# A change to a kernel

A Trainium2 kernel in Tile for eight cores. Each change is traced through the code before it is run; then its result is given, and at the end why.

## The reference

~~~python
import numpy as np
import jax
import jax.numpy as jnp
def _softmax(x, axis=-1):
    return jax.nn.softmax(x, axis=axis)
def _gelu(x):
    return jax.nn.gelu(x, approximate=True)
def _silu(x):
    return jax.nn.silu(x)
def _sigmoid(x):
    return jax.nn.sigmoid(x)
def _layernorm(x, axis=-1, eps=1e-05):
    m = jnp.mean(x, axis=axis, keepdims=True)
    v = jnp.var(x, axis=axis, keepdims=True)
    return (x - m) / jnp.sqrt(v + eps)
def _scatter_add(tgt, idx, src, axis=0):
    return tgt.at[idx].add(src)
def _segment_sum(src, seg, n):
    return jax.ops.segment_sum(src, seg, n)
kernel_name = 'mk_xattn_ffn_d1_seqx_r2_340537'
def setup_float32(seed: int=0):
    np.random.seed(seed)
    _w = jnp.asarray
    def _rec_inputs():
        import jax
        import jax.numpy as jnp
        _rk = jax.random.key(0)
        x = -0.000125 + 0.9999 * jax.random.normal(jax.random.fold_in(_rk, 1), (8, 512, 2048), jnp.float32)
        _lenS = 512 - jax.random.randint(jax.random.fold_in(_rk, 7), (8,), 0, max(1, 512 // 4) + 1, jnp.int32)
        _lenS2 = 512 - jax.random.randint(jax.random.fold_in(_rk, 8), (8,), 0, max(1, 512 // 4) + 1, jnp.int32)
        _ctx_4096P = jax.random.normal(jax.random.fold_in(_rk, 11), (8, 16, 2048), jnp.float32)
        _ctx_4096c = jax.random.dirichlet(jax.random.fold_in(_rk, 511), 0.3 * jnp.ones((16,), jnp.float32), (8, 512))
        _ctx_4096t = jnp.einsum('bsk,bkd->bsd', _ctx_4096c, _ctx_4096P)
        _ctx_4096t = _ctx_4096t * jax.lax.rsqrt(jnp.mean(jnp.square(_ctx_4096t)) + 1e-12) * 0.953939
        ctx_4096 = -1.52775e-05 + 0.999936 * (_ctx_4096t + 0.3 * jax.random.normal(jax.random.fold_in(_rk, 611), (8, 512, 2048), jnp.float32))
        return (x, ctx_4096)
    x, ctx_4096 = _rec_inputs()
    def _L0_xattn_setup():
        import jax, jax.numpy as jnp
        import numpy as np
        H = 8
        C = 2
        def _autocorrelation(Q, K, V):
            B, L, D = Q.shape
            d = D // H
            q = Q.reshape(B, L, H, d).transpose(0, 2, 1, 3)
            k = K.reshape(B, L, H, d).transpose(0, 2, 1, 3)
            v = V.reshape(B, L, H, d).transpose(0, 2, 1, 3)
            qf = jnp.fft.fft(q, axis=2)
            kf = jnp.fft.fft(k, axis=2)
            corr = jnp.fft.ifft(qf * jnp.conj(kf), axis=2).real
            topk = int(C * np.log(L))
            w, idx = jax.lax.top_k(corr.transpose(0, 1, 3, 2), topk)
            w = jax.nn.softmax(w, axis=-1)
            pos = jnp.arange(L)[:, None]
            out = jnp.zeros_like(v)
            for i in range(topk):
                g = jnp.minimum(idx[:, :, None, :, i] + pos, L - 1)
                out = out + w[:, :, None, :, i] * jnp.take_along_axis(v, g, axis=2)
            return out.transpose(0, 2, 1, 3).reshape(B, L, D)
        key = jax.random.key(0)
        k1, k2, k3 = jax.random.split(key, 3)
        B, L, D = (16, 256, 2048)
        Q = jax.random.normal(k1, (B, L, D), dtype=jnp.float32)
        K = jax.random.normal(k2, (B, L, D), dtype=jnp.float32)
        V = jax.random.normal(k3, (B, L, D), dtype=jnp.float32)
        return {'Q': Q, 'K': K, 'V': V}
    _L0_xattn_all = _L0_xattn_setup()
    _L0_xattn_in = {k: v for k, v in _L0_xattn_all.items() if k in ()}
    del _L0_xattn_all
    def _L0_ffn_setup():
        import jax, jax.numpy as jnp
        import numpy as np
        key = jax.random.key(0)
        k = jax.random.split(key, 6)
        x = jax.random.normal(k[0], (4, 1024, 2048), jnp.float32)
        W = jax.random.normal(k[1], (2048, 2048), jnp.float32) * 0.02
        bias = jax.random.normal(k[2], (2048,), jnp.float32) * 0.02
        A = jax.random.normal(k[3], (16, 16, 2048), jnp.float32) * 0.02
        Bf = jax.random.normal(k[4], (16, 2048, 16), jnp.float32) * 0.02
        coeffs = jax.random.uniform(k[5], (16,), jnp.float32)
        scales = jnp.full((16,), 0.5, jnp.float32)
        return {'x': x, 'W': W, 'bias': bias, 'A': A, 'Bf': Bf, 'coeffs': coeffs, 'scales': scales}
    _L0_ffn_all = _L0_ffn_setup()
    _L0_ffn_in = {k: v for k, v in _L0_ffn_all.items() if k in ('W', 'bias', 'A', 'Bf', 'coeffs', 'scales')}
    del _L0_ffn_all
    return {'x': x, 'ctx_4096': ctx_4096, 'L0_ffn_W': _L0_ffn_in['W'], 'L0_ffn_bias': _L0_ffn_in['bias'], 'L0_ffn_A': _L0_ffn_in['A'], 'L0_ffn_Bf': _L0_ffn_in['Bf'], 'L0_ffn_coeffs': _L0_ffn_in['coeffs'], 'L0_ffn_scales': _L0_ffn_in['scales']}
def reference_float32(x, ctx_4096, L0_ffn_W, L0_ffn_bias, L0_ffn_A, L0_ffn_Bf, L0_ffn_coeffs, L0_ffn_scales):
    import jax
    import jax.numpy as jnp
    def _L0_xattn_ref(Q, K, V):
        import jax, jax.numpy as jnp
        import numpy as np
        H = 8
        C = 2
        def _autocorrelation(Q, K, V):
            B, L, D = Q.shape
            d = D // H
            q = Q.reshape(B, L, H, d).transpose(0, 2, 1, 3)
            k = K.reshape(B, L, H, d).transpose(0, 2, 1, 3)
            v = V.reshape(B, L, H, d).transpose(0, 2, 1, 3)
            qf = jnp.fft.fft(q, axis=2)
            kf = jnp.fft.fft(k, axis=2)
            corr = jnp.fft.ifft(qf * jnp.conj(kf), axis=2).real
            topk = int(C * np.log(L))
            w, idx = jax.lax.top_k(corr.transpose(0, 1, 3, 2), topk)
            w = jax.nn.softmax(w, axis=-1)
            pos = jnp.arange(L)[:, None]
            out = jnp.zeros_like(v)
            for i in range(topk):
                g = jnp.minimum(idx[:, :, None, :, i] + pos, L - 1)
                out = out + w[:, :, None, :, i] * jnp.take_along_axis(v, g, axis=2)
            return out.transpose(0, 2, 1, 3).reshape(B, L, D)
        return _autocorrelation(Q, K, V)
    def _L0_ffn_ref(x, W, bias, A, Bf, coeffs, scales):
        import jax, jax.numpy as jnp
        import numpy as np
        out = jnp.einsum('bsd,od->bso', x, W) + bias
        xa = jnp.einsum('bsd,erd->ebsr', x, A)
        w = coeffs * scales
        upd = jnp.einsum('ebsr,eor,e->bso', xa, Bf, w)
        return out + upd
    x = x + _L0_xattn_ref(_layernorm(x, axis=-1), ctx_4096, ctx_4096)
    x = x + _L0_ffn_ref(_layernorm(x, axis=-1), L0_ffn_W, L0_ffn_bias, L0_ffn_A, L0_ffn_Bf, L0_ffn_coeffs, L0_ffn_scales)
    return x
_drawn_inputs = setup_float32
def setup_float32(seed=0):
    import zlib
    import numpy as np
    out = dict(_drawn_inputs(seed))
    spreads = {'L0_ffn_scales': (0.5, 0.6)}
    factors = {'L0_ffn_bias': 4.778, 'L0_ffn_coeffs': 2.712}
    for name, (base, spread) in spreads.items():
        noise = np.random.default_rng([zlib.crc32(name.encode()), seed]).standard_normal(out[name].shape)
        drawn = base * np.exp(spread * noise) if base else spread * noise
        out[name] = jnp.asarray(drawn.astype(out[name].dtype))
    for name, factor in factors.items():
        out[name] = (out[name] * factor).astype(out[name].dtype)
    return out
def setup_inputs():
    return {k: jnp.asarray(v).astype(jnp.bfloat16) for k, v in setup_float32(0).items()}
def reference(**inputs):
    out = reference_float32(**{k: v.astype(jnp.float32) for k, v in inputs.items()})
    return jax.tree.map(lambda v: v.astype(jnp.bfloat16), out)
~~~

## The kernel

This version passes the check below.

~~~python
import numpy as np
import concourse.bass as bass
import concourse.tile as tile
from concourse import mybir
from concourse.libnrt import (
    PhysicalAddress,
    get_dma_mask_from_physical,
    logical_to_physical_core_id,
)
BF = mybir.dt.bfloat16
FH = mybir.dt.float16
F32 = mybir.dt.float32
OP = mybir.AluOpType
ACT = mybir.ActivationFunctionType
ENG = mybir.EngineType
GROUPS = [list(range(8))]
P = 128
CORES = ("core_a", "core_b", "hbm")
def input_shard_spec():
    return {
        "x": (CORES, None, None),
        "ctx_4096": (CORES, None, None),
        "L0_ffn_W": (CORES, None),
        "L0_ffn_Bf": (None, CORES, None),
    }
def _bases():
    s = 1 / np.sqrt(512.0)
    ks = np.concatenate([[256], np.arange(1, 256)])[None, :]
    cyc, odd = 2 * np.pi * ks / 512, 2 * np.pi * (2 * np.arange(256)[None, :] + 1) / 1024
    j = np.arange(256)[:, None]
    h = np.where(j == 0, 0.5, 1.0)
    FC, FS, NC, NS = (s * f(w * (j - 255.5)) for w in (cyc, odd) for f in (np.cos, np.sin))
    KC, KS, KN, KM = (s * f(w * j) * h for w in (cyc, odd) for f in (np.cos, np.sin))
    FC[:, 0] = 0
    KS[:, 0] = 0
    dc = np.zeros((256, 128))
    dc[:, 0] = h[:, 0] / 1024
    last = np.zeros((128, 128))
    last[0, 0] = 0.5
    wr = np.where(ks.T == 256, 1.0, 2.0)
    t = np.arange(256)[None, :] + 0.5
    IC, IS = wr * np.cos(cyc.T * t), -wr * np.sin(cyc.T * t)
    IC[0] = 0
    HC, HS = np.cos(odd.T * t), -np.sin(odd.T * t)
    fold = lambda m: m.reshape(2, 128, -1).transpose(1, 0, 2).reshape(128, -1)
    fwd = np.concatenate([fold(m) for m in (FC, FS, KC, KS, dc)] + [last] + [fold(m) for m in (KN, KM, NC, NS)], 1)
    inv = np.concatenate([fold(m) for m in (IC, IS, IC / 2, IS / 2, HC, HS)], 1)
    eye = np.eye(128)
    eyes = np.concatenate([eye, eye, eye, -eye, eye[::-1]], 1)
    return (a.astype(np.float16) for a in (fwd, inv, eyes))
def kernel(tc, ins, outs):
    nc = tc.nc
    x, ctx = ins["x"], ins["ctx_4096"]
    W, A, Bf = ins["L0_ffn_W"], ins["L0_ffn_A"], ins["L0_ffn_Bf"]
    out = outs[0]
    fwd_np, inv_np, eyes_np = _bases()
    fwd_d = nc.inline_tensor(fwd_np, name="fwd_basis")
    inv_d = nc.inline_tensor(inv_np, name="inv_basis")
    eyes_d = nc.inline_tensor(eyes_np, name="eyes")
    NFW = fwd_np.shape[1]
    land = nc.dram_tensor("land", [3, 7, P * 1024], BF)
    from contextlib import ExitStack
    with ExitStack() as es:
        pool = lambda name, bufs=1, **k: es.enter_context(tc.sbuf_pool(name=name, bufs=bufs, **k))
        const = pool("const")
        keep = pool("keep")
        small = pool("small", 4)
        mids = ExitStack()
        mpool = lambda name, bufs: mids.enter_context(tc.sbuf_pool(name=name, bufs=bufs))
        mid, dbl, tri, quad = mpool("mid", 1), mpool("dbl", 2), mpool("tri", 3), mpool("quad", 4)
        ps = es.enter_context(tc.psum_pool(name="ps", bufs=2))
        xt = keep.tile([P, 4, 2048], BF, name="xt")
        x2 = xt[:].bitcast(FH)
        wall = keep.tile([P, 8, 16, 256], FH, name="wall")
        wmine = keep.tile([P, 16, 256], FH, name="wmine")
        fwd = const.tile([P, NFW], FH, name="fwd")
        inv = const.tile([P, 6, 2, 256], FH, name="inv")
        eyes = const.tile([P, 640], FH, name="eyes")
        vl = const.tile([P, 2048], BF, name="vl")
        eyeb = const.tile([P, P], BF, name="eyeb")
        bt = const.tile([P, 2, 256], FH, name="bt")
        eps = const.tile([P, 1], F32, name="eps")
        junk = const.tile([P, 1], F32, name="junk")
        avg = const.tile([P, P], FH, name="avg")
        xi = const.tile([P, 2], mybir.dt.int32, name="xi")
        ki = const.tile([P, 2, 4], mybir.dt.int32, name="ki")
        ones = const.tile([1, P], FH, name="ones")
        mv1 = const.tile([P, 4, 2], F32, name="mv1")
        rs1 = const.tile([P, 4], F32, name="rs1")
        wa = wall[:, 0:2].rearrange("p a j o -> p (a j o)").bitcast(BF).rearrange("p (i d) -> p i d", i=4)
        mrow = wall[:, 3, 0, :]
        jk = wall[:, 2, 0:8].rearrange("p j o -> p (j o)")
        tt, ts = nc.vector.tensor_tensor, nc.vector.tensor_scalar
        at = bass.IndirectOffsetOnAxis
        order, first_order = ExitStack(), ExitStack()
        order.enter_context(tc.manual_schedule(engines={ENG.PE, ENG.Activation, ENG.DVE}))
        first_order.enter_context(tc.manual_schedule(engines={ENG.Pool, ENG.SP}))
        nc.vector.memset(eps[:], 1e-5)
        nc.vector.memset(avg[:], -1 / 2048.0)
        nc.vector.memset(ones[:], 1.0)
        nc.scalar.activation(junk[:], eps[:], ACT.Sqrt)
        nc.gpsimd.iota(xi[:], pattern=[[-P, 2]], base=511, channel_multiplier=-1)
        for j in range(2):
            nc.sync.dma_start(out=xt[:, j, :], in_=x[0, j * P : (j + 1) * P, :])
            last_x = nc.gpsimd.indirect_dma_start(out=xt[:, 2 + j, :], out_offset=None, in_=x[0], in_offset=at(ap=xi[:, j : j + 1], axis=0))
        nc.gpsimd.iota(ki[:], pattern=[[-P * 4, 2], [1, 4]], base=1020, channel_multiplier=-4)
        kts = []
        def load_ctx(c):
            kt = dbl.tile([P, 4, 512], BF, name="kt")
            first = nc.sync.dma_start(out=kt[:, 0:2, :], in_=ctx[0, 255:511, c * 512 : (c + 1) * 512].rearrange("(j p) f -> p j f", p=P))
            for j in range(2):
                nc.gpsimd.indirect_dma_start(
                    out=kt[:, 2 + j, :],
                    out_offset=None,
                    in_=ctx[0].rearrange("r (c f) -> (r c) f", c=4),
                    in_offset=at(ap=ki[:, j, c : c + 1], axis=0),
                )
            nc.sync.dma_start(out=vl[:, c * 512 : (c + 1) * 512], in_=ctx[0, 511, c * 512 : (c + 1) * 512].partition_broadcast(P))
            kts.append(kt)
            return first
        load_ctx(0)
        nc.gpsimd.dma_start(out=fwd[:, 0:2432], in_=fwd_d[:, 0:2432])
        nc.gpsimd.dma_start(out=inv[:, 0:2], in_=inv_d[:, 0:1024].rearrange("p (m t f) -> p m t f", m=2, t=2))
        tc.add_manual_dep(
            load_ctx(1).ins,
            last_x.ins.name,
            mybir.DependencyInfo(mybir.DependencyClass.Sync, mybir.DependencyReason.DATA),
            reason="x first",
        )
        nc.gpsimd.dma_start(out=fwd[:, 2432:NFW], in_=fwd_d[:, 2432:NFW])
        bfl = wall[:, 3, 2:4, :].bitcast(BF)
        cw = small.tile([P, 2, 2], BF, name="cw", bufs=1)
        wv = small.tile([P, 2], F32, name="wv", bufs=1)
        def load_weights():
            nc.sync.dma_start(out=eyes[:], in_=eyes_d[:, :])
            nc.sync.dma_start(out=wa[:, 0:2, :], in_=W[:, :].rearrange("(h p) d -> p h d", p=P))
            for h in range(2):
                nc.sync.dma_start(
                    out=bfl[:, h, :].rearrange("p (e r) -> p e r", e=16),
                    in_=Bf[:, h * P : (h + 1) * P, :].rearrange("e o r -> o e r"),
                )
                for i, nm in enumerate(("L0_ffn_coeffs", "L0_ffn_scales")):
                    src = ins[nm][h * 8 : (h + 1) * 8].unsqueeze(1).unsqueeze(2).to_broadcast([8, 16, 1])
                    nc.sync.dma_start(out=cw[:, h, i : i + 1], in_=src)
            nc.sync.dma_start(out=wa[:, 2:4, :], in_=A[:, :, :].rearrange("e r d -> (e r) d").rearrange("(h p) d -> p h d", p=P))
            nc.sync.dma_start(out=inv[:, 2:6], in_=inv_d[:, 1024:3072].rearrange("p (m t f) -> p m t f", m=4, t=2))
        FC, FS, KC, KS, KN, KM, NC, NS = range(8)
        fb = lambda m, t, f: fwd[:, m * 512 + (m >= 4) * 384 + t * 256 + f * P :][:, 0:P]
        IC, IS, GC, GS, HC, HS = range(6)
        vl2 = vl[:].bitcast(FH)
        def dft(dst, m, src, extra=(), tag="a"):
            for f in range(2):
                out = ps.tile([P, 512], F32, name="dftps", tag=tag, bufs=4 if tag == "a" else 2)
                mms = [(fb(m, t, f), src[:, t, :]) for t in range(2)] + (list(extra) if f == 0 else [])
                for i, (a, b) in enumerate(mms):
                    nc.tensor.matmul(out[:], lhsT=a, rhs=b, start=(i == 0), stop=(i == len(mms) - 1))
                nc.scalar.copy(dst[:, f, :], out[:])
        KF, K, QF, Q, S = ([None] * 4 for _ in range(5))
        def k_fold(c, eng, parts=range(3)):
            cs = slice(c * 512, (c + 1) * 512)
            kt = kts[c]
            if 0 in parts:
                KF[c] = dbl.tile([P, 2, 512], FH, name="ke"), kt[:, 0:2, :].bitcast(FH)
            ke, ko = KF[c]
            if 0 in parts:
                eng.tensor_tensor(out=ke[:], in0=kt[:, 0:2, :], in1=kt[:, 2:4, :], op=OP.add)
            if 1 in parts:
                eng.tensor_tensor(out=ko, in0=kt[:, 0:2, :], in1=kt[:, 2:4, :], op=OP.subtract)
            if 2 in parts:
                eng.tensor_tensor(out=ke[:], in0=ke[:], in1=vl2[:, cs].unsqueeze(1).to_broadcast([P, 2, 512]), op=OP.subtract)
        def k_cyc(c, parts=(0, 1)):
            ke, ko = KF[c]
            if 0 in parts:
                K[c] = tri.tile([P, 4, 512], FH, name="kc"), tri.tile([P, 4, 512], FH, name="ks")
                dft(K[c][0][:, 0:2], KC, ke)
            if 1 in parts:
                const_part = [(fwd[:, 2048 + t * P : 2176 + t * P], ke[:, t, :]) for t in range(2)]
                const_part.append((fwd[0:1, 2304:2432], vl2[0:1, c * 512 : (c + 1) * 512]))
                dft(K[c][1][:, 0:2], KS, ko, const_part)
        def k_odd(c):
            (ke, ko), (kc, ks) = KF[c], K[c]
            dft(kc[:, 2:4], KN, ke)
            dft(ks[:, 2:4], KM, ko)
        def q_norm(c, later=False):
            cs = slice(c * 512, (c + 1) * 512)
            xn = dbl.tile([P, 4, 512], FH, name="xn")
            QF[c] = dbl.tile([P, 2, 512], FH, name="qe"), xn
            def tile(j):
                ts(out=xn[:, j, :], in0=xt[:, j, cs], scalar1=mv1[:, j, 0:1], scalar2=rs1[:, j : j + 1], op0=OP.subtract, op1=OP.mult)
            parts = [lambda j=j: tile(j) for j in range(4)]
            if later:
                return parts
            for f in parts:
                f()
        def q_pair(c):
            qe, xn = QF[c]
            tt(out=qe[:], in0=xn[:, 0:2, :], in1=xn[:, 2:4, :], op=OP.add)
            tt(out=xn[:, 0:2, :], in0=xn[:, 0:2, :], in1=xn[:, 2:4, :], op=OP.subtract)
        def q_dft(c):
            qe, qo = QF[c]
            Q[c] = qc, qs = mid.tile([P, 2, 512], FH, name="qc"), mid.tile([P, 2, 512], FH, name="qs")
            dft(qc[:], FC, qe)
            dft(qs[:], FS, qo[:, 0:2, :])
        def cross(c, meanwhile=()):
            (qc, qs), (kc, ks) = Q[c], K[c]
            S[c] = s = mid.tile([P, 2, 2, 512], FH, name="S")
            tt(out=s[:, 0], in0=qc[:], in1=kc[:, 0:2], op=OP.mult)
            for f in meanwhile[:2]:
                f()
            tt(out=s[:, 1], in0=qs[:], in1=kc[:, 0:2], op=OP.mult)
            for f in meanwhile[2:]:
                f()
            tt(out=qc[:], in0=qc[:], in1=ks[:, 0:2], op=OP.mult)
            tt(out=qs[:], in0=qs[:], in1=ks[:, 0:2], op=OP.mult)
            tt(out=s[:, 1], in0=qc[:], in1=s[:, 1], op=OP.subtract)
            tt(out=s[:, 0], in0=s[:, 0], in1=qs[:], op=OP.add)
        scs, eos = {}, {}
        def corr(c, ct):
            cp = ps.tile([P, 2, 256], F32, name="cp", tag="corr")
            for m in range(2):
                for f in range(2):
                    nc.tensor.matmul(cp[:, m, :], lhsT=S[c][:, m, f, ct * P : (ct + 1) * P], rhs=inv[:, IC + m, f, :], start=(f == 0), stop=(f == 1))
            eo = dbl.tile([P, 2, 256], F32, name="eo")
            nc.scalar.copy(eo[:], cp[:])
            eos[c, ct] = eo
        def corr_sum(c, ct, eng=nc.gpsimd):
            eo = eos[c, ct]
            sc = quad.tile([P, 2, 257], F32, name="sc")
            scs[c, ct] = sc
            flat = sc[:].rearrange("p a b -> p (a b)")
            pool_tt = eng.tensor_tensor
            pool_tt(out=flat[:, 1:256], in0=eo[:, 0, 0:255], in1=eo[:, 1, 0:255], op=OP.add)
            pool_tt(out=flat[:, 257:512], in0=eo[:, 0, 1:256], in1=eo[:, 1, 1:256], op=OP.subtract)
            pool_tt(out=flat[:, 512:513], in0=eo[:, 0, 255:256], in1=eo[:, 1, 255:256], op=OP.add)
            pool_tt(out=flat[:, 0:1], in0=eo[:, 0, 0:1], in1=eo[:, 1, 0:1], op=OP.subtract)
        wns = {}
        def top(c, cts):
            ws = []
            for ct in cts:
                m8, n8 = small.tile([P, 8], F32, name="m8"), small.tile([P, 8], F32, name="n8")
                nm = small.tile([P, 2], F32, name="nm")
                ex = quad.tile([P, 2, 256], FH, name="ex")
                rest = dbl.tile([P, 2, 256], F32, name="rest")
                wns[c, ct] = ex, nm
                ws.append((scs[c, ct][:, :, 0:256], m8, n8, nm, ex, rest))
            for cp, m8, n8, nm, ex, rest in ws:
                nc.vector.max(out=m8[:], in_=cp)
            for cp, m8, n8, nm, ex, rest in ws:
                ts(out=nm[:, 0:1], in0=m8[:, 0:1], scalar1=-1.0, scalar2=None, op0=OP.mult)
                nc.scalar.activation(ex[:], cp, ACT.Exp, bias=nm[:, 0:1], scale=1.0)
            for cp, m8, n8, nm, ex, rest in ws:
                nc.vector.match_replace(out=rest[:], in_to_replace=m8[:], in_values=cp, imm_value=-3.0e38)
            for cp, m8, n8, nm, ex, rest in ws:
                nc.vector.max(out=n8[:], in_=rest[:])
            for cp, m8, n8, nm, ex, rest in ws:
                nc.vector.scalar_tensor_tensor(out=ex[:], in0=cp, scalar=n8[:, 3:4], in1=ex[:], op0=OP.is_ge, op1=OP.mult, accum_out=nm[:, 1:2])
            for cp, m8, n8, nm, ex, rest in ws:
                nc.vector.reciprocal(nm[:, 1:2], nm[:, 1:2])
        def top_scale(c, ct, eng=None):
            ex, nm = wns[c, ct]
            if eng:
                eng.tensor_scalar(out=ex[:], in0=ex[:], scalar1=nm[:, 1:2], scalar2=None, op0=OP.mult)
            else:
                nc.scalar.mul(ex[:], ex[:], nm[:, 1:2])
        WF = [None] * 4
        def w_fold(c, ct):
            if ct == 0:
                WF[c] = mid.tile([P, 4, 512], FH, name="wf")
            wn = wns[c, ct][0]
            wp = ps.tile([P, 4, P], F32, name="wp", tag="corr")
            for t in range(2):
                o2 = wp[:, 2 * t : 2 * t + 2, :]
                for h in range(2):
                    nc.tensor.matmul(o2, lhsT=wn[:, h, t * P : (t + 1) * P], rhs=eyes[:, h * 256 : (h + 1) * 256], start=(h == 0), stop=(h == 1))
            nc.scalar.copy(WF[c][:, :, ct * P : (ct + 1) * P], wp[:])
        WS = [None] * 4
        def w_dft(c, parts=range(4)):
            wfr = WF[c][:].rearrange("p (t e) c -> p e t c", e=2)
            if 0 in parts:
                new = (lambda nm: mid.tile([P, 4, 512], FH, name=nm)) if c < 3 else (lambda nm: dbl.tile([P, 4, 512], FH, name="xn"))
                WS[c] = new("wc"), new("ws")
            wc, ws = WS[c]
            other = "a" if c < 3 else "conv"
            for i in parts:
                cs = slice(i // 2 * 2, i // 2 * 2 + 2)
                dft((wc, ws)[i % 2][:, cs], (FC, FS, NC, NS)[i], wfr[:, i % 2], tag=other if i % 2 else "a")
        PR = [None] * 4
        def conv_mul(c):
            (kc, ks), (wc, ws) = K[c], WS[c]
            pr = mid.tile([P, 4, 512], FH, name="pr")[:] if c < 3 else mid.tile([P, 2, 2, 512], FH, name="S")[:].rearrange("p a b f -> p (a b) f")
            PR[c] = pr, kc
            for h in (slice(0, 4),) if c < 3 else (slice(0, 2), slice(2, 4)):
                tt(out=pr[:, h], in0=kc[:, h], in1=wc[:, h], op=OP.mult)
                tt(out=kc[:, h], in0=kc[:, h], in1=ws[:, h], op=OP.mult)
                tt(out=wc[:, h], in0=ks[:, h], in1=wc[:, h], op=OP.mult)
                tt(out=ws[:, h], in0=ks[:, h], in1=ws[:, h], op=OP.mult)
                tt(out=kc[:, h], in0=kc[:, h], in1=wc[:, h], op=OP.subtract)
                tt(out=pr[:, h], in0=pr[:, h], in1=ws[:, h], op=OP.add)
        cvs, evs, uvs = {}, {}, {}
        def conv(c, i):
            t, o = divmod(i, 2)
            re, im = PR[c]
            cv = cvs[c, i] = ps.tile([P, 512], F32, name="cv", tag="conv")
            g, h = ((GC, re), (HS, im)) if o == 0 else ((HC, re), (GS, im))
            mms = [(inv[:, m, f, t * P : (t + 1) * P], src[:, f + (2 if m >= HC else 0), :]) for m, src in (g, h) for f in range(2)]
            if o == 0:
                mms.insert(0, (ones[:], K[c][1][0:1, 0, :]))
            for k, (a, b) in enumerate(mms):
                nc.tensor.matmul(cv[:], lhsT=a, rhs=b, start=(k == 0), stop=(k == len(mms) - 1))
        def conv_out(c, i, eng=None):
            t, o = divmod(i, 2)
            if o == 0:
                evs[c, t] = mid.tile([P, 2, 512], FH, name="ev")
            ev = evs[c, t]
            nc.scalar.copy(ev[:, o, :], cvs[c, i][:])
            if o == 1:
                eng = eng or nc.gpsimd
                uv = uvs[c, t] = mid.tile([P, 2, 512], FH, name="uv")
                eng.tensor_tensor(out=uv[:, 0, :], in0=ev[:, 0, :], in1=ev[:, 1, :], op=OP.add)
                eng.tensor_tensor(out=uv[:, 1, :], in0=ev[:, 0, :], in1=ev[:, 1, :], op=OP.subtract)
        def residual(c, t, eng):
            both = slice(t, t + 3, 2)
            cs = slice(c * 512, (c + 1) * 512)
            eng.tensor_tensor(out=x2[:, both, cs], in0=uvs[c, t][:], in1=xt[:, both, cs], op=OP.add)
        def w_small():
            for g in range(2):
                pt = ps.tile([P, 2, P], BF, name="pt", tag="conv")
                for h in range(2):
                    nc.tensor.transpose(pt[:, h, :], bfl[:, h, g * P : (g + 1) * P], eyeb[:])
                nc.scalar.mul(bt[:, g, :].rearrange("p (h q) -> p h q", h=2), pt[:], wv[:, g : g + 1])
        def w_eff(j):
            pw = ps.tile([P, 2, 256], F32, name="pw", tag="conv")
            for k in range(2):
                ds = slice((j + k) * P, (j + k + 1) * P)
                for g in range(2):
                    nc.tensor.matmul(pw[:, k, :], lhsT=wa[:, 2 + g, ds], rhs=bt[:, g, :], start=(g == 0), stop=False)
                for h in range(2):
                    nc.tensor.matmul(pw[:, k, h * P : (h + 1) * P], lhsT=wa[:, h, ds], rhs=eyes[:, 0:P], start=False, stop=(h == 1))
            nc.scalar.copy(wmine[:, j : j + 2, :], pw[:])
        def w_centre():
            pm = ps.tile([P, 256], F32, name="pm", tag="conv")
            for j in range(16):
                nc.tensor.matmul(pm[:], lhsT=avg[:], rhs=wmine[:, j, :], start=(j == 0), stop=(j == 15))
            return lambda: nc.scalar.copy(mrow, pm[:])
        def w_subtract(j, eng):
            eng.tensor_tensor(out=wmine[:, j : j + 4, :], in0=wmine[:, j : j + 4, :], in1=mrow.unsqueeze(1).to_broadcast([P, 4, 256]), op=OP.add)
        gathers = ExitStack()
        def w_gather():
            cc = gathers.enter_context(tc.collective(replica_groups=GROUPS, shared_outs=[wall[:]], sems=1))
            inc = cc.remote_dma_broadcast_einops(
                wall[:].rearrange("p r j o -> p r (j o)"),
                wmine[:].rearrange("p j o -> p (j o)"),
                remote_sem=cc.sems[0],
                repeat="R p f -> S p R f",
            )
            return lambda: cc.wait_inc(cc.sems[0], inc, acquire=[wall[:]])
        xT = lambda l: wmine[:, (l % 2) * 8 : (l % 2) * 8 + 8, :].rearrange("p a (b q) -> p (a b) q", b=2)
        def transp(l, j0, n):
            tp = ps.tile([P, n, P], FH, name="tp", tag="corr")
            for j in range(n):
                nc.tensor.transpose(tp[:, j, :], x2[:, l, (j0 + j) * P : (j0 + j + 1) * P], eyes[:, 0:P])
            nc.scalar.copy(xT(l)[:, j0 : j0 + n, :], tp[:])
        new_fp = lambda n=1024: [ps.tile([P, 512], F32, name="fp", tag="a", bufs=4) for _ in range(-(-n // 512))]
        def unflip(l):
            for c in range(4):
                cs = slice(c * 512, (c + 1) * 512)
                fl = ps.tile([P, 512], F32, name="fl", tag=("conv", "corr")[c % 2])
                nc.tensor.matmul(fl[:], lhsT=eyes[:, 512:640], rhs=x2[:, l, cs], start=True, stop=True)
                nc.scalar.copy(x2[:, l, cs], fl[:])
        def ffn(fp, l, o0, js, n=1024):
            w = min(n, 512)
            for o in range(0, n, 512):
                r = (o0 + o) // 256
                for j in js:
                    nc.tensor.matmul(
                        fp[o // 512][:, 0:w].rearrange("p (r o) -> p r o", o=256),
                        lhsT=xT(l)[:, j, :],
                        rhs=wall[:, r : r + w // 256, j, :],
                        start=(j == 0),
                        stop=(j == 15),
                    )
        def double_last(c, eng=None):
            cs = slice(c * 512, (c + 1) * 512)
            if eng:
                eng.tensor_scalar(out=vl2[:, cs], in0=vl[:, cs], scalar1=2.0, scalar2=None, op0=OP.mult)
            else:
                nc.scalar.mul(vl2[:, cs], vl[:, cs], 2.0)
        double_last(0)
        sm = small.tile([P, 2], F32, name="sm")
        nc.scalar.activation(jk, xt[:, 2, :], ACT.Square, accum_out=sm[:, 1:2])
        nc.scalar.activation(jk, xt[:, 2, :], ACT.Identity, accum_out=sm[:, 0:1])
        load_weights()
        for j in (0, 1, 3):
            st = small.tile([P, 4, 6], F32, name="st")
            for c in range(4):
                nc.vector.bn_stats(out=st[:, c, :], in_=xt[:, j, c * 512 : (c + 1) * 512])
            nc.vector.bn_aggr(out=mv1[:, j, :], in_=st[:])
        ts(out=sm[:], in0=sm[:], scalar1=1 / 2048.0, scalar2=None, op0=OP.mult)
        nc.vector.tensor_copy(mv1[:, 2, 0:1], sm[:, 0:1])
        tt(out=mv1[:, 2, 1:2], in0=sm[:, 0:1], in1=sm[:, 0:1], op=OP.mult)
        tt(out=mv1[:, 2, 1:2], in0=sm[:, 1:2], in1=mv1[:, 2, 1:2], op=OP.subtract)
        nc.scalar.activation(rs1[:], mv1[:, :, 1], ACT.Sqrt, bias=eps[:], scale=1.0)
        nc.scalar.activation(junk[:], eps[:], ACT.Exp)
        for part in (0, 2, 1):
            k_fold(0, nc.gpsimd, [part])
        nc.vector.reciprocal(rs1[:], rs1[:])
        q_norm(0)
        q_pair(0)
        warm = ps.tile([P, 512], F32, name="warm", tag="conv")
        for i in range(32):
            nc.tensor.matmul(warm[:], lhsT=avg[:], rhs=xt[:, i // 12, (i % 4) * 512 : (i % 4 + 1) * 512], start=True, stop=True)
        k_cyc(0, [0])
        q_dft(0)
        k_cyc(0, [1])
        double_last(1)
        k_fold(1, nc.gpsimd)
        cross(0, q_norm(1, True))
        q_pair(1)
        k_odd(0)
        corr(0, 0)
        corr_sum(0, 0, nc.vector)
        corr(0, 1)
        corr_sum(0, 1)
        load_ctx(2)
        nc.vector.tensor_copy(eyeb[:], eyes[:, 0:P])
        tt(out=wv[:], in0=cw[:, :, 0], in1=cw[:, :, 1], op=OP.mult)
        q_dft(1)
        top(0, (0, 1))
        k_cyc(1)
        corr(0, 2)
        corr_sum(0, 2)
        corr(0, 3)
        corr_sum(0, 3)
        def two(f, c, i, *a):
            f(c, i, *a)
            f(c, i + 1, *a)
        w_small()
        k_odd(1)
        double_last(2, nc.vector)
        k_fold(2, nc.gpsimd)
        for j in range(0, 10, 2):
            w_eff(j)
        two(top_scale, 0, 0, nc.vector)
        for j in range(10, 16, 2):
            w_eff(j)
        cross(1)
        two(corr, 1, 0)
        two(corr_sum, 1, 0)
        load_ctx(3)
        q_norm(2)
        q_pair(2)
        top(0, (2, 3))
        two(w_fold, 0, 0)
        q_dft(2)
        two(corr, 1, 2)
        two(corr_sum, 1, 2)
        mean_out = w_centre()
        top(1, (0, 1))
        double_last(3)
        two(top_scale, 0, 2)
        mean_out()
        for j in range(0, 16, 4):
            w_subtract(j, nc.vector if j < 8 else nc.gpsimd)
        gathered = w_gather()
        k_fold(3, nc.gpsimd)
        k_cyc(2)
        two(w_fold, 0, 2)
        w_dft(0)
        two(top_scale, 1, 0)
        two(w_fold, 1, 0)
        cross(2)
        two(corr, 2, 0)
        two(corr_sum, 2, 0)
        q_norm(3)
        q_pair(3)
        k_odd(2)
        conv_mul(0)
        two(conv, 0, 0)
        two(conv_out, 0, 0)
        top(1, (2, 3))
        q_dft(3)
        two(corr, 2, 2)
        two(corr_sum, 2, 2)
        residual(0, 0, nc.gpsimd)
        two(conv, 0, 2)
        top(2, (0, 1))
        two(top_scale, 1, 2)
        k_cyc(3)
        two(w_fold, 1, 2)
        two(conv_out, 0, 2)
        residual(0, 1, nc.gpsimd)
        two(top_scale, 2, 0)
        w_dft(1, [0, 1])
        cross(3)
        top(2, (2, 3))
        w_dft(1, [2, 3])
        gathered()
        gathers.close()
        fps = [new_fp()]
        transp(0, 0, 4)
        two(w_fold, 2, 0)
        two(corr, 3, 0)
        two(corr_sum, 3, 0)
        two(top_scale, 2, 2)
        ffn(fps[0], 0, 0, range(4))
        k_odd(3)
        two(corr, 3, 2)
        two(corr_sum, 3, 2)
        two(w_fold, 2, 2)
        conv_mul(1)
        top(3, (0, 1))
        two(conv, 1, 0)
        two(conv_out, 1, 0)
        residual(1, 0, nc.gpsimd)
        w_dft(2, [0])
        top(3, (2, 3))
        w_dft(2, [1, 2, 3])
        two(top_scale, 3, 0, nc.vector)
        two(top_scale, 3, 2, nc.vector)
        two(conv, 1, 2)
        two(conv_out, 1, 2)
        residual(1, 1, nc.gpsimd)
        conv_mul(2)
        two(w_fold, 3, 0)
        two(w_fold, 3, 2)
        w_dft(3)
        transp(0, 4, 4)
        two(conv, 2, 0)
        two(conv_out, 2, 0)
        nc.scalar.activation(junk[:], wns[3, 3][1][:, 1:2], ACT.Sqrt)
        ffn(fps[0], 0, 0, range(4, 8))
        residual(2, 0, nc.gpsimd)
        conv_mul(3)
        two(conv, 2, 2)
        first_order.close()
        bias = vl
        nc.sync.dma_start(out=bias[:], in_=ins["L0_ffn_bias"][:].partition_broadcast(P))
        stats = {}
        def rstd2(l, cs):
            if l not in stats:
                stats[l] = small.tile([P, 4, 6], F32, name="st2"), small.tile([P, 4], F32, name="mv2")
            st, mv = stats[l]
            for c in cs:
                nc.vector.bn_stats(out=st[:, c, :], in_=x2[:, l, c * 512 : (c + 1) * 512])
            if 3 in cs:
                nc.vector.bn_aggr(out=mv[:, 0:2], in_=st[:])
                nc.scalar.activation(mv[:, 3:4], mv[:, 1:2], ACT.Sqrt, bias=eps[:], scale=1.0)
                nc.vector.reciprocal(mv[:, 3:4], mv[:, 3:4])
        def add_bias(l, c0, n):
            cs = slice(c0 * 512, (c0 + n) * 512)
            tt(out=x2[:, l, cs], in0=x2[:, l, cs], in1=bias[:, cs], op=OP.add)
        pieces = [(l, o0, 1024) for l in range(2) for o0 in (0, 1024)] + [(2, 0, 512), (2, 512, 512), (2, 1024, 512), (2, 1536, 512), (3, 0, 512), (3, 512, 512), (3, 1024, 512), (3, 1536, 256), (3, 1792, 256)]
        def finish(ob, k, fp):
            l, o0, n = pieces[k]
            for o in range(0, n, 512):
                w = min(n, 512)
                nc.vector.scalar_tensor_tensor(
                    out=ob[:, o : o + w],
                    in0=fp[o // 512][:, 0:w],
                    scalar=stats[l][1][:, 3:4],
                    in1=x2[:, l, o0 + o : o0 + o + w],
                    op0=OP.mult,
                    op1=OP.add,
                )
        rstd2(0, range(2))
        rstd2(1, range(2))
        conv_out(2, 2)
        conv_out(2, 3, nc.vector)
        residual(2, 1, nc.vector)
        fps.append(new_fp())
        ffn(fps[1], 0, 1024, range(4))
        two(conv, 3, 0)
        transp(0, 8, 4)
        ffn(fps[1], 0, 1024, range(4, 8))
        ffn(fps[0], 0, 0, range(8, 12))
        ffn(fps[1], 0, 1024, range(8, 12))
        conv_out(3, 0)
        conv_out(3, 1, nc.vector)
        residual(3, 0, nc.vector)
        rstd2(0, range(2, 4))
        two(conv, 3, 2)
        transp(0, 12, 4)
        add_bias(0, 0, 4)
        conv_out(3, 2)
        conv_out(3, 3, nc.vector)
        residual(3, 1, nc.vector)
        ffn(fps[0], 0, 0, range(12, 16))
        ob0 = fwd[:, 0:1024].bitcast(BF)
        finish(ob0, 0, fps[0])
        transp(1, 0, 8)
        rstd2(1, [2])
        mids.close()
        fin = pool("fin", 1, reuse_waits="tile")
        lands = []
        for k, (l, o0, n) in enumerate(pieces):
            if k < 3:
                lands.append(land[k].rearrange("r (p o) -> p r o", p=P))
            else:
                lands.append(fin.tile([P, 7, n], BF, name=f"land{k}")[:])
        def finish_cols(cc, k, fp):
            l, o0, n = pieces[k]
            os_ = slice(o0, o0 + n)
            if k == 0:
                ob = ob0
            else:
                ob = fin.tile([P, 1024], BF, name="ob", bufs=4)[:]
                finish(ob, k, fp)
            row = (0, 128, 384, 256)[l]
            ls = slice(row, row + P)
            ld = lands[k]
            for arm in tc.SwitchCoreId([ENG.Pool, ENG.SP], n=128):
                r = arm.logical % 8
                base = arm.logical - r
                phys = lambda q: logical_to_physical_core_id(base + q, arm.node_id_4, trn_type="TRN2")
                if r == 0:
                    if k == 0:
                        cc.wait_entry_barrier(synchronizes=[land[:]] + lands[3:])
                    tot = sum(bin(get_dma_mask_from_physical(phys(q), arm.pa.phys)).count("1") for q in range(1, 8))
                    nc.sync.dma_start(out=out[0, ls, os_], in_=ob[:, 0:n])
                    cc.wait_inc(cc.sems[k], tot, acquire=[ld])
                    nc.sync.dma_start(out=out[1:8, ls, os_].rearrange("r p o -> p r o"), in_=ld)
                else:
                    dp = PhysicalAddress.from_phys(phys(0), node_id=arm.node_id_4)
                    cc.remote_dma(
                        ld[:, r - 1, :],
                        ob[:, 0:n],
                        remote_sem=cc.sems[k],
                        pid=dp.pnc,
                        routing_id=dp.rid,
                        dma_engine_mask=get_dma_mask_from_physical(arm.pa.phys, dp.phys),
                    )
        with tc.collective(replica_groups=GROUPS, shared_outs=[land[:]] + lands[3:], sems=len(pieces)) as cc:
            for k, (l, o0, n) in enumerate(pieces):
                if k == 2:
                    rstd2(1, [3])
                    add_bias(1, 0, 4)
                if l == 0:
                    fp = fps[k]
                    if k == 1:
                        ffn(fp, l, o0, range(12, 16))
                        transp(1, 8, 8)
                        unflip(2)
                else:
                    fp = new_fp(n)
                    ffn(fp, l, o0, range(16), n)
                if k == 2:
                    unflip(3)
                if o0 == 0 and l in (1, 2):
                    transp(l + 1, 0, 8)
                    transp(l + 1, 8, 8)
                finish_cols(cc, k, fp)
                if o0 == 0 and l in (1, 2):
                    rstd2(l + 1, range(4))
                    add_bias(l + 1, 0, 4)
        order.close()
~~~

## The check

Each version is built for the chip and then run in the instruction-level simulator with its race detector on. The run must end, and the outputs must be finite and agree with the reference within bounds. A version can fail by a data race, a semaphore race, a deadlock, NaN or inf, wrong values, a read of memory that it has not written, or a refusal by the build. The simulator fills memory that was never written with NaN and refuses most reads of bytes that still belong to an earlier tile. Tile gives a tile its slot at its first write; tiles of one tag take their slots in the order in which the code first writes them, while other ready work may be reordered; a deadlock over slots is found when the kernel is built.

## Change 1, to the kernel above

~~~diff
--- before.py
+++ after.py
@@ -44,7 +44,10 @@
     HC, HS = np.cos(odd.T * t), -np.sin(odd.T * t)
     fold = lambda m: m.reshape(2, 128, -1).transpose(1, 0, 2).reshape(128, -1)
     fwd = np.concatenate([fold(m) for m in (FC, FS, KC, KS, dc)] + [last] + [fold(m) for m in (KN, KM, NC, NS)], 1)
-    inv = np.concatenate([fold(m) for m in (IC, IS, IC / 2, IS / 2, HC, HS)], 1)
+    GC = IC / 2
+    GC[0] = 1
+    KS[0, 0] = 0.5
+    inv = np.concatenate([fold(m) for m in (IC, IS, GC, IS / 2, HC, HS)], 1)
     eye = np.eye(128)
     eyes = np.concatenate([eye, eye, eye, -eye, eye[::-1]], 1)
     return (a.astype(np.float16) for a in (fwd, inv, eyes))
@@ -84,7 +87,6 @@
         avg = const.tile([P, P], FH, name="avg")
         xi = const.tile([P, 2], mybir.dt.int32, name="xi")
         ki = const.tile([P, 2, 4], mybir.dt.int32, name="ki")
-        ones = const.tile([1, P], FH, name="ones")
         mv1 = const.tile([P, 4, 2], F32, name="mv1")
         rs1 = const.tile([P, 4], F32, name="rs1")
         wa = wall[:, 0:2].rearrange("p a j o -> p (a j o)").bitcast(BF).rearrange("p (i d) -> p i d", i=4)
@@ -97,7 +99,6 @@
         first_order.enter_context(tc.manual_schedule(engines={ENG.Pool, ENG.SP}))
         nc.vector.memset(eps[:], 1e-5)
         nc.vector.memset(avg[:], -1 / 2048.0)
-        nc.vector.memset(ones[:], 1.0)
         nc.scalar.activation(junk[:], eps[:], ACT.Sqrt)
         nc.gpsimd.iota(xi[:], pattern=[[-P, 2]], base=511, channel_multiplier=-1)
         for j in range(2):
@@ -166,6 +167,8 @@
                 eng.tensor_tensor(out=ke[:], in0=kt[:, 0:2, :], in1=kt[:, 2:4, :], op=OP.add)
             if 1 in parts:
                 eng.tensor_tensor(out=ko, in0=kt[:, 0:2, :], in1=kt[:, 2:4, :], op=OP.subtract)
+                if c:
+                    eng.tensor_copy(ko[0:1, 0, :], vl2[0:1, cs])
             if 2 in parts:
                 eng.tensor_tensor(out=ke[:], in0=ke[:], in1=vl2[:, cs].unsqueeze(1).to_broadcast([P, 2, 512]), op=OP.subtract)
         def k_cyc(c, parts=(0, 1)):
@@ -175,7 +178,8 @@
                 dft(K[c][0][:, 0:2], KC, ke)
             if 1 in parts:
                 const_part = [(fwd[:, 2048 + t * P : 2176 + t * P], ke[:, t, :]) for t in range(2)]
-                const_part.append((fwd[0:1, 2304:2432], vl2[0:1, c * 512 : (c + 1) * 512]))
+                if c == 0:
+                    const_part.append((fwd[0:1, 2304:2432], vl2[0:1, 0:512]))
                 dft(K[c][1][:, 0:2], KS, ko, const_part)
         def k_odd(c):
             (ke, ko), (kc, ks) = KF[c], K[c]
@@ -292,8 +296,10 @@
             for h in (slice(0, 4),) if c < 3 else (slice(0, 2), slice(2, 4)):
                 tt(out=pr[:, h], in0=kc[:, h], in1=wc[:, h], op=OP.mult)
                 tt(out=kc[:, h], in0=kc[:, h], in1=ws[:, h], op=OP.mult)
+                tt(out=ws[:, h], in0=ks[:, h], in1=ws[:, h], op=OP.mult)
+                if h.start == 0:
+                    (nc.gpsimd if c < 3 else nc.vector).tensor_copy(ws[0:1, 0, :], ks[0:1, 0, :])
                 tt(out=wc[:, h], in0=ks[:, h], in1=wc[:, h], op=OP.mult)
-                tt(out=ws[:, h], in0=ks[:, h], in1=ws[:, h], op=OP.mult)
                 tt(out=kc[:, h], in0=kc[:, h], in1=wc[:, h], op=OP.subtract)
                 tt(out=pr[:, h], in0=pr[:, h], in1=ws[:, h], op=OP.add)
         cvs, evs, uvs = {}, {}, {}
@@ -303,8 +309,6 @@
             cv = cvs[c, i] = ps.tile([P, 512], F32, name="cv", tag="conv")
             g, h = ((GC, re), (HS, im)) if o == 0 else ((HC, re), (GS, im))
             mms = [(inv[:, m, f, t * P : (t + 1) * P], src[:, f + (2 if m >= HC else 0), :]) for m, src in (g, h) for f in range(2)]
-            if o == 0:
-                mms.insert(0, (ones[:], K[c][1][0:1, 0, :]))
             for k, (a, b) in enumerate(mms):
                 nc.tensor.matmul(cv[:], lhsT=a, rhs=b, start=(k == 0), stop=(k == len(mms) - 1))
         def conv_out(c, i, eng=None):
~~~

### Trace

1. The diff, hunk by hunk.
 - `_bases`: adds `GC = IC / 2`, `GC[0] = 1` and `KS[0, 0] = 0.5`, all placed between the line that builds `fwd` and the line that builds `inv`. `inv` slot 2 now takes `GC`.
 - `ones` tile and its memset go.
 - `k_fold`, part 1: for c > 0, a [1, 512] copy from `vl2[0:1, cs]` into `ko[0:1, 0, :]`, on `eng`.
 - `k_cyc`: the matmul of `fwd[0:1, 2304:2432]` with `vl2` stays only for c == 0.
 - `conv_mul`: the `ws = ks*ws` product moves before `wc = ks*wc`, and a [1, 512] copy puts `ks[0, 0]` into `ws[0, 0]`.
 - `conv`: the `ones` matmul on `K[c][1][0:1, 0, :]` goes.

2. What row 0 of `ks` meant before. `KS[:, 0] = 0` zeroes column 0, so output partition 0 of f = 0 is fed only by `const_part`: `dc[:, 0] = h/1024` on `ke`, and `last[0, 0] = 0.5` on `vl2` partition 0. Since `vl2` is 2 × `vl`, the second term is 1.0 × the last context row. `ke` has had `vl2` subtracted, so the first term is the mean of (v − v[511]), and the second restores v[511]. This DC value was then broadcast by `ones`.

3. Does the new conv path deliver that DC value? `IC[0] = 0` is set above, so `IC / 2` has a zero row 0, and `GC[0] = 1` makes all 256 entries 1. After `fold`, row 0 sits at partition 0, f = 0, for t = 0 and 1. `conv` with o == 0 uses `(GC, re)`, so `re[0, 0, :]` is added to all outputs, as `ones` did. `re` is `pr`.
 In `conv_mul`, `pr = kc*wc`, and `wc[0, 0]` comes from `FC` with `FC[:, 0] = 0`, so it is exactly zero. Then `kc = kc*ws` reads the old `ws`, `ws = ks*ws` overwrites it, the copy sets `ws[0, 0] = ks[0, 0]`, and `pr + ws` gives the DC value at row 0. Nothing after needs the old `ws`. For c = 0, 1, 2 `h` is `slice(0, 4)` and start is 0. For c = 3 the first slice starts at 0 and is copied; the second, 2:4, is not. The conv side is equivalent.

4. Does the extra 1 in `GC` meet other uses? `GC` appears only in `conv` for o == 0; o == 1 uses `(HC, re)` and `(GS, im)`. `corr` uses `IC + m`, i.e. slots 0 and 1, where row 0 of `IC` stays 0. `GC = IC / 2` is a new array, so `IC` is not altered. No leak there.

5. Ordering of the Pool copy in `conv_mul`. It reads `ks` and writes `ws`, while the following DVE `wc = ks*wc` and `kc - wc` touch neither in conflict. `pr + ws` reads the copied row and gets its wait from Tile's dependency tracking. Both operands are SBUF fp16 at partition 0, which GpSimd may reach. In code order, every Pool neighbour before it, such as `corr_sum(2, 1)` for c = 0, depends only on earlier code, so no cycle is formed. `ks` loses a late reader, which only frees its `tri` slot sooner.

6. The copy in `k_fold`. For c = 1, 2, 3 `eng` is `nc.gpsimd`; `double_last(1)`, `double_last(2, nc.vector)` and `double_last(3)` each stand before the matching `k_fold` in code, so `vl2[0:1, cs]` holds twice the last row. The copy follows the subtract that writes `ko`. Row j = 0 of `ko` is lost by it: does anything need it? `KS` and `KM` have row 0 as sin(0) × h = 0, so no column weights it. The overwrite is harmless, and it carries the value into the `KS` matmul provided that the basis has 0.5 at [0, 0].

7. Does the basis have that 0.5? The order in `_bases` is:
 `fwd = np.concatenate([fold(m) for m in (FC, FS, KC, KS, dc)] + ...)`, then `GC = IC / 2`, `GC[0] = 1`, `KS[0, 0] = 0.5`, then `inv = ...`.
 `np.concatenate` evaluates at once and copies its inputs into a new array. The store into `KS` comes after, and `KS` is not used in `inv`. The final `a.astype(np.float16)` is a lazy generator, yet it converts the `fwd` array already built. The device basis therefore keeps `KS[0, 0] = 0`.

8. Effect by block. c = 0: `const_part` still has the `last` term, `ko` is not overwritten, `KS[0, 0]` is 0; DC is right. c = 1: `dft(..., KS, ko, const_part)` runs at f = 0 two `KS` matmuls and two `dc` matmuls. Partition 0 gets 0 × `vl2` plus the mean of (v − v[511]); the 0.5 × `vl2` = v[511] term is missing. c = 2 and c = 3 are the same.

9. Could the missing term be restored elsewhere? `fwd[0:1, 2304:2432]` is now used only under `if c == 0`. `cross` multiplies `ks[0, 0]` into `s[:, 0]` row 0, which `IC[0] = 0` discards, and `qc[0, 0]` is 0, so the scores are unaffected. `conv` receives only `pr[0, 0]`. Nothing adds v[511] back.

10. Size of the error. Channels 512 to 2047 lack the context's last row in the attention output at every position, an addend of spread about 1 beside `x` of spread about 1. It also enters the second norm and the FFN, so every output channel moves. No rounding-sized bound would cover it. All numbers stay finite: a zero weight times a written, finite `vl2` row.

11. Remaining build concerns. Dropping `ones` shrinks space; its only readers went with it. In `conv` the first matmul still has `start=(k == 0)`, now a full-128-row one, over the same [128, 512] fp32 bank; the group has four matmuls and its last has `stop`.

12. Weighing. The misplaced `KS[0, 0] = 0.5` holds on every schedule and is a pure value fault. No ordering, slot or operand fault was found that would precede it. The forecast is finite but wrong outputs.

Verdict before the run: it gives wrong values (chance of passing: 3 in 100).

### Result

The version gave wrong values.

~~~text
AssertionError: relative error 6.225650e-01 > 2e-2
assert 0.622564982450626 < 0.02
~~~

## Trying a fix

Steps 7 and 8 found it: `KS[0, 0] = 0.5` runs after `fwd` has been built, so for c = 1, 2, 3 the weight on the copied `vl2` row stays 0. The relative error of 0.6226 against 2e-2 fits that missing term. The weight must be set before `np.concatenate`.

~~~diff
--- before.py
+++ after.py
@@ -34,4 +34,5 @@
     FC[:, 0] = 0
     KS[:, 0] = 0
+    KS[0, 0] = 0.5
     dc = np.zeros((256, 128))
     dc[:, 0] = h[:, 0] / 1024
@@ -47,5 +48,4 @@
     GC = IC / 2
     GC[0] = 1
-    KS[0, 0] = 0.5
     inv = np.concatenate([fold(m) for m in (IC, IS, GC, IS / 2, HC, HS)], 1)
     eye = np.eye(128)
~~~

Column 0 of `KS` now gives 0.5 × `vl2` = v[511] for c = 1, 2, 3. The new risk is c = 0, which keeps the `last` term and has no copy. There `ko[0, 0]` is context row 255 minus row 255 (`ki` starts at 1020 / 4), exactly zero, so nothing is added twice. No instruction, tile or wait changes. A fault hidden behind the wrong values, such as a race on the row copies, is the remaining doubt and seems unlikely. Chance of passing: 95 in 100.

The patched version passed the check.

The pass confirms that storing `KS[0, 0] = 0.5` before the concatenation cures the wrong values, and that c = 0, left with its `last` matmul, is not counted twice. No order is added and no part of the change is given up: the copies in `k_fold` and `conv_mul` stay on the engines where it put them, Pool except for the `conv_mul` copy of c = 3, which is on `nc.vector`. The patched version was not run on a chip.

## Why change 1 failed

The rule is NumPy's, and the order of the lines is the code's: `np.concatenate` copies its arguments when it runs, so a later store into one of them reaches no table built from it. Before the change, `last[0, 0] = 0.5` was stored ahead of the concatenation and used for every c. A chip would load the same faulty table, so it would be wrong too (not run).

The trace in hindsight. The forecast was right. Step 7 decided it, with steps 8 and 9 showing that nothing restores the term. Step 2 is false in "the first term is the mean of (v − v[511])", and step 8 repeats "the mean": `dc` holds `h[:, 0] / 1024`, and the folded rows weighted by `h` sum rows 0 to 510, so the term is that sum over 1024, half of the 512-row mean. The missing v[511] is unaffected by this. The patched version keeps the Pool copies of steps 5 and 6 and passed, which bears out that they bring no race or deadlock in the check.

To carry over. When a constant is moved into a host-built basis, check that it is stored before the `np.concatenate` that copies the array, and that each block which lost the old term reads the new entry.
